# Re-timed software-pipeline schedule: order of the K/Q projection slots, the weight pieces and the rounding lags in a decoder layer

A Trainium2 kernel in raw Bass, reviewed for correctness before it was run.

## The reference

~~~python
import numpy as np
import jax
import jax.numpy as jnp
def _softmax(x, axis=-1):
    return jax.nn.softmax(x, axis=axis)
def _gelu(x):
    return jax.nn.gelu(x, approximate=True)
def _silu(x):
    return jax.nn.silu(x)
def _sigmoid(x):
    return jax.nn.sigmoid(x)
def _layernorm(x, axis=-1, eps=1e-05):
    m = jnp.mean(x, axis=axis, keepdims=True)
    v = jnp.var(x, axis=axis, keepdims=True)
    return (x - m) / jnp.sqrt(v + eps)
def _scatter_add(tgt, idx, src, axis=0):
    return tgt.at[idx].add(src)
def _segment_sum(src, seg, n):
    return jax.ops.segment_sum(src, seg, n)
kernel_name = 'mk_decoder_postln_d1_seqx_r8_d68129'
def setup_inputs(seed: int=0):
    np.random.seed(seed)
    _w = jnp.asarray
    def _rec_inputs():
        import jax
        import jax.numpy as jnp
        _rk = jax.random.key(seed)
        x = 7.22e-05 + 1 * jax.random.normal(jax.random.fold_in(_rk, 1), (4, 256, 256), jnp.float32)
        _lenS = 256 - jax.random.randint(jax.random.fold_in(_rk, 7), (4,), 0, max(1, 256 // 4) + 1, jnp.int32)
        _lenS2 = 256 - jax.random.randint(jax.random.fold_in(_rk, 8), (4,), 0, max(1, 256 // 4) + 1, jnp.int32)
        _ctx_1024P = jax.random.normal(jax.random.fold_in(_rk, 11), (4, 16, 128), jnp.float32)
        _ctx_1024c = jax.random.dirichlet(jax.random.fold_in(_rk, 511), 0.3 * jnp.ones((16,), jnp.float32), (4, 256))
        _ctx_1024t = jnp.einsum('bsk,bkd->bsd', _ctx_1024c, _ctx_1024P)
        _ctx_1024t = _ctx_1024t * jax.lax.rsqrt(jnp.mean(jnp.square(_ctx_1024t)) + 1e-12) * 0.953939
        ctx_1024 = 2.81802e-05 + 1.00001 * (_ctx_1024t + 0.3 * jax.random.normal(jax.random.fold_in(_rk, 611), (4, 256, 128), jnp.float32))
        return (x, ctx_1024)
    x, ctx_1024 = _rec_inputs()
    def _L0_attn_setup():
        import jax, jax.numpy as jnp
        import numpy as np
        B, T, C = (1, 512, 256)
        H, HK, D = (16, 4, 128)
        W = 128
        THETA = 10000.0
        def sine_table(features, length, max_timescale):
            fraction = jnp.arange(0, features, 2, dtype=jnp.float32) / features
            timescale = max_timescale ** fraction
            ang = jnp.arange(length, dtype=jnp.float32)[:, None] / timescale[None, :]
            ang = jnp.concatenate([ang, ang], axis=-1)
            return (jnp.sin(ang), jnp.cos(ang))
        def rotate_half(x):
            x1, x2 = jnp.split(x, 2, axis=-1)
            return jnp.concatenate([-x2, x1], axis=-1)
        def apply_rope(u, sin, cos):
            return u * cos[None, :, None, :] + rotate_half(u) * sin[None, :, None, :]
        key = jax.random.key(seed)
        ks = jax.random.split(key, 5)
        std = 0.02
        return {'x': jax.random.normal(ks[0], (B, T, C), jnp.float32), 'q_kernel': jax.random.normal(ks[1], (C, H * D), jnp.float32) * std, 'k_kernel': jax.random.normal(ks[2], (C, HK * D), jnp.float32) * std, 'v_kernel': jax.random.normal(ks[3], (C, HK * D), jnp.float32) * std, 'out_kernel': jax.random.normal(ks[4], (H * D, C), jnp.float32) * std}
    _L0_attn_all = _L0_attn_setup()
    _L0_attn_in = {k: v for k, v in _L0_attn_all.items() if k in ('q_kernel', 'k_kernel', 'v_kernel', 'out_kernel')}
    del _L0_attn_all
    def _L0_xattn_setup():
        import jax, jax.numpy as jnp
        import numpy as np
        key = jax.random.key(seed)
        ks = jax.random.split(key, 6)
        B, L, N, C, D = (8, 64, 256, 128, 128)
        return {'teacher_logits': jax.random.normal(ks[0], (B, L, N), dtype=jnp.float32), 'teacher_features': jax.random.normal(ks[1], (B, N, C), dtype=jnp.float32), 'Wq': jax.random.normal(ks[2], (D, C), dtype=jnp.float32) * (1.0 / np.sqrt(C)), 'bq': jnp.zeros((D,), dtype=jnp.float32), 'Wk': jax.random.normal(ks[3], (D, C), dtype=jnp.float32) * (1.0 / np.sqrt(C)), 'bk': jnp.zeros((D,), dtype=jnp.float32)}
    _L0_xattn_all = _L0_xattn_setup()
    _L0_xattn_in = {k: v for k, v in _L0_xattn_all.items() if k in ('Wq', 'bq', 'Wk', 'bk')}
    del _L0_xattn_all
    def _L0_ffn_setup():
        import jax, jax.numpy as jnp
        import numpy as np
        D_MODEL, D_FF, NS, NR, KR = (256, 176, 2, 16, 4)
        B, S = (4, 256)
        def _moe_forward(u, shared_w1, shared_b1, shared_w2, shared_b2, routed_w1, routed_b1, routed_w2, routed_b2, centroids, bias):
            b, s, d = u.shape
            flat = u.reshape(-1, d)
            T = flat.shape[0]
            h = jax.nn.relu(jnp.einsum('td,ndf->ntf', flat, shared_w1) + shared_b1[:, None, :])
            shared_out = jnp.einsum('ntf,nfd->td', h, shared_w2) + shared_b2.sum(0)
            out = flat + shared_out
            scores = jax.nn.sigmoid(flat @ centroids.T) + bias
            vals, idx = jax.lax.top_k(scores, KR)
            gating = jnp.zeros_like(scores).at[jnp.arange(T)[:, None], idx].set(vals)
            gating = gating / jnp.clip(gating.sum(-1, keepdims=True), 1e-08)
            def step(acc, ew):
                w1, b1, w2, b2, g = ew
                hj = jax.nn.relu(flat @ w1 + b1)
                yj = hj @ w2 + b2
                return (acc + yj * g[:, None], None)
            rout0 = jnp.zeros_like(flat)
            rout, _ = jax.lax.scan(step, rout0, (routed_w1, routed_b1, routed_w2, routed_b2, gating.T))
            return (out + rout).reshape(b, s, d)
        key = jax.random.key(seed)
        ks = jax.random.split(key, 10)
        s1 = 1.0 / np.sqrt(D_MODEL)
        s2 = 1.0 / np.sqrt(D_FF)
        return {'u': jax.random.normal(ks[0], (B, S, D_MODEL), dtype=jnp.float32), 'shared_w1': jax.random.normal(ks[1], (NS, D_MODEL, D_FF), dtype=jnp.float32) * s1, 'shared_b1': jnp.zeros((NS, D_FF), dtype=jnp.float32), 'shared_w2': jax.random.normal(ks[2], (NS, D_FF, D_MODEL), dtype=jnp.float32) * s2, 'shared_b2': jnp.zeros((NS, D_MODEL), dtype=jnp.float32), 'routed_w1': jax.random.normal(ks[3], (NR, D_MODEL, D_FF), dtype=jnp.float32) * s1, 'routed_b1': jnp.zeros((NR, D_FF), dtype=jnp.float32), 'routed_w2': jax.random.normal(ks[4], (NR, D_FF, D_MODEL), dtype=jnp.float32) * s2, 'routed_b2': jnp.zeros((NR, D_MODEL), dtype=jnp.float32), 'centroids': jax.random.normal(ks[5], (NR, D_MODEL), dtype=jnp.float32) * s1, 'bias': jnp.zeros((NR,), dtype=jnp.float32)}
    _L0_ffn_all = _L0_ffn_setup()
    _L0_ffn_in = {k: v for k, v in _L0_ffn_all.items() if k in ('shared_w1', 'shared_b1', 'shared_w2', 'shared_b2', 'routed_w1', 'routed_b1', 'routed_w2', 'routed_b2', 'centroids', 'bias')}
    del _L0_ffn_all
    return {'x': x, 'ctx_1024': ctx_1024, 'L0_attn_q_kernel': _L0_attn_in['q_kernel'], 'L0_attn_k_kernel': _L0_attn_in['k_kernel'], 'L0_attn_v_kernel': _L0_attn_in['v_kernel'], 'L0_attn_out_kernel': _L0_attn_in['out_kernel'], 'L0_xattn_Wq': _L0_xattn_in['Wq'], 'L0_xattn_bq': _L0_xattn_in['bq'], 'L0_xattn_Wk': _L0_xattn_in['Wk'], 'L0_xattn_bk': _L0_xattn_in['bk'], 'L0_ffn_shared_w1': _L0_ffn_in['shared_w1'], 'L0_ffn_shared_b1': _L0_ffn_in['shared_b1'], 'L0_ffn_shared_w2': _L0_ffn_in['shared_w2'], 'L0_ffn_shared_b2': _L0_ffn_in['shared_b2'], 'L0_ffn_routed_w1': _L0_ffn_in['routed_w1'], 'L0_ffn_routed_b1': _L0_ffn_in['routed_b1'], 'L0_ffn_routed_w2': _L0_ffn_in['routed_w2'], 'L0_ffn_routed_b2': _L0_ffn_in['routed_b2'], 'L0_ffn_centroids': _L0_ffn_in['centroids'], 'L0_ffn_bias': _L0_ffn_in['bias']}
def reference(x, ctx_1024, L0_attn_q_kernel, L0_attn_k_kernel, L0_attn_v_kernel, L0_attn_out_kernel, L0_xattn_Wq, L0_xattn_bq, L0_xattn_Wk, L0_xattn_bk, L0_ffn_shared_w1, L0_ffn_shared_b1, L0_ffn_shared_w2, L0_ffn_shared_b2, L0_ffn_routed_w1, L0_ffn_routed_b1, L0_ffn_routed_w2, L0_ffn_routed_b2, L0_ffn_centroids, L0_ffn_bias):
    import jax
    import jax.numpy as jnp
    def _L0_attn_ref(x, q_kernel, k_kernel, v_kernel, out_kernel):
        import jax, jax.numpy as jnp
        import numpy as np
        B, T, C = (1, 512, 256)
        H, HK, D = (16, 4, 128)
        W = 128
        THETA = 10000.0
        def sine_table(features, length, max_timescale):
            fraction = jnp.arange(0, features, 2, dtype=jnp.float32) / features
            timescale = max_timescale ** fraction
            ang = jnp.arange(length, dtype=jnp.float32)[:, None] / timescale[None, :]
            ang = jnp.concatenate([ang, ang], axis=-1)
            return (jnp.sin(ang), jnp.cos(ang))
        def rotate_half(x):
            x1, x2 = jnp.split(x, 2, axis=-1)
            return jnp.concatenate([-x2, x1], axis=-1)
        def apply_rope(u, sin, cos):
            return u * cos[None, :, None, :] + rotate_half(u) * sin[None, :, None, :]
        b, t, c = x.shape
        q = jnp.dot(x, q_kernel).reshape(b, t, H, D)
        k = jnp.dot(x, k_kernel).reshape(b, t, HK, D)
        v = jnp.dot(x, v_kernel).reshape(b, t, HK, D)
        sin, cos = sine_table(D, t, THETA)
        q = apply_rope(q, sin, cos)
        k = apply_rope(k, sin, cos)
        rep = H // HK
        k = jnp.repeat(k, rep, axis=2)
        v = jnp.repeat(v, rep, axis=2)
        nb = t // W
        qb = q.reshape(b, nb, W, H, D)
        kb = k.reshape(b, nb, W, H, D)
        vb = v.reshape(b, nb, W, H, D)
        pad = ((0, 0), (1, 0), (0, 0), (0, 0), (0, 0))
        kp = jnp.pad(kb, pad)
        vp = jnp.pad(vb, pad)
        kw = jnp.concatenate([kp[:, :-1], kp[:, 1:]], axis=2)
        vw = jnp.concatenate([vp[:, :-1], vp[:, 1:]], axis=2)
        scale = 1.0 / np.sqrt(D)
        scores = jnp.einsum('bnqhd,bnkhd->bnhqk', qb, kw).astype(jnp.float32) * scale
        p = jnp.arange(W)[:, None]
        j = jnp.arange(2 * W)[None, :]
        base = (j >= p) & (j <= p + W)
        blk = jnp.arange(nb)[:, None, None]
        mask = base[None] & ((blk > 0) | (j[None] >= W))
        scores = jnp.where(mask[None, :, None], scores, jnp.float32(-1e+30))
        probs = jax.nn.softmax(scores, axis=-1).astype(v.dtype)
        ob = jnp.einsum('bnhqk,bnkhd->bnqhd', probs, vw)
        out = ob.reshape(b, t, H * D)
        return jnp.dot(out, out_kernel)
    def _L0_xattn_ref(teacher_logits, teacher_features, Wq, bq, Wk, bk):
        import jax, jax.numpy as jnp
        import numpy as np
        query = jnp.einsum('bnc,dc->bnd', teacher_features, Wq) + bq
        key = jnp.einsum('bnc,dc->bnd', teacher_features, Wk) + bk
        energy = jnp.einsum('bnd,bmd->bnm', query, key)
        attention = jax.nn.softmax(energy, axis=-1)
        x_m = jnp.einsum('bln,bmn->blm', teacher_logits, attention)
        return x_m
    def _L0_ffn_ref(u, shared_w1, shared_b1, shared_w2, shared_b2, routed_w1, routed_b1, routed_w2, routed_b2, centroids, bias):
        import jax, jax.numpy as jnp
        import numpy as np
        D_MODEL, D_FF, NS, NR, KR = (256, 176, 2, 16, 4)
        B, S = (4, 256)
        def _moe_forward(u, shared_w1, shared_b1, shared_w2, shared_b2, routed_w1, routed_b1, routed_w2, routed_b2, centroids, bias):
            b, s, d = u.shape
            flat = u.reshape(-1, d)
            T = flat.shape[0]
            h = jax.nn.relu(jnp.einsum('td,ndf->ntf', flat, shared_w1) + shared_b1[:, None, :])
            shared_out = jnp.einsum('ntf,nfd->td', h, shared_w2) + shared_b2.sum(0)
            out = flat + shared_out
            scores = jax.nn.sigmoid(flat @ centroids.T) + bias
            vals, idx = jax.lax.top_k(scores, KR)
            gating = jnp.zeros_like(scores).at[jnp.arange(T)[:, None], idx].set(vals)
            gating = gating / jnp.clip(gating.sum(-1, keepdims=True), 1e-08)
            def step(acc, ew):
                w1, b1, w2, b2, g = ew
                hj = jax.nn.relu(flat @ w1 + b1)
                yj = hj @ w2 + b2
                return (acc + yj * g[:, None], None)
            rout0 = jnp.zeros_like(flat)
            rout, _ = jax.lax.scan(step, rout0, (routed_w1, routed_b1, routed_w2, routed_b2, gating.T))
            return (out + rout).reshape(b, s, d)
        return _moe_forward(u, shared_w1, shared_b1, shared_w2, shared_b2, routed_w1, routed_b1, routed_w2, routed_b2, centroids, bias)
    x = _layernorm(x + _L0_attn_ref(x, L0_attn_q_kernel, L0_attn_k_kernel, L0_attn_v_kernel, L0_attn_out_kernel), axis=-1)
    x = _layernorm(x + _L0_xattn_ref(x, ctx_1024, L0_xattn_Wq, L0_xattn_bq, L0_xattn_Wk, L0_xattn_bk), axis=-1)
    x = _layernorm(x + _L0_ffn_ref(x, L0_ffn_shared_w1, L0_ffn_shared_b1, L0_ffn_shared_w2, L0_ffn_shared_b2, L0_ffn_routed_w1, L0_ffn_routed_b1, L0_ffn_routed_w2, L0_ffn_routed_b2, L0_ffn_centroids, L0_ffn_bias), axis=-1)
    return x
_drawn_inputs = setup_inputs
def setup_inputs(seed=0):
    import zlib
    import numpy as np
    out = dict(_drawn_inputs(seed))
    spreads = {'L0_xattn_bq': (0.0, 0.1),
     'L0_xattn_bk': (0.0, 0.8),
     'L0_ffn_shared_b1': (0.0, 0.1),
     'L0_ffn_shared_b2': (0.0, 0.1),
     'L0_ffn_routed_b1': (0.0, 0.542),
     'L0_ffn_routed_b2': (0.0, 0.368),
     'L0_ffn_bias': (0.0, 0.1)}
    factors = {'L0_attn_q_kernel': 4.944, 'L0_attn_k_kernel': 5.504}
    for name, (base, spread) in spreads.items():
        noise = np.random.default_rng([zlib.crc32(name.encode()), seed]).standard_normal(out[name].shape)
        drawn = base * np.exp(spread * noise) if base else spread * noise
        out[name] = jnp.asarray(drawn.astype(out[name].dtype))
    for name, factor in factors.items():
        out[name] = (out[name] * factor).astype(out[name].dtype)
    return out
~~~

## The kernel before

This version passed the check below.

Parts that the change does not touch are left out, as marked.

~~~python
from contextlib import ExitStack
import itertools
import numpy as np
import concourse.bass as bass
from concourse import mybir
F32 = mybir.dt.float32
F32R = mybir.dt.float32r
ALU = mybir.AluOpType
ACT = mybir.ActivationFunctionType
AX = mybir.AxisListType
P = 128
B, T, C = 4, 256, 256
KC = C // P
TT = T // P
NT = B * TT
H, HK, D = 16, 4, 128
G = H // HK
W = 128
SCALE = float(1.0 / np.sqrt(D))
MASKED = -1e30
CX = 128
CROSS = 2 * D + 64
NS, NR, KR, FF = 2, 16, 4, 176
NE = NS + NR
F = NE * FF
NC = -(-F // P)
LAST = F - (NC - 1) * P
UNGATED = NS * FF // P
TOP = NC - 1
UP_COLS = LAST + NR
DOWN_ROWS = LAST + NR + NS
NI = 2 * NC
AFTER = 3
EPS = 1e-5
THETA = 10000.0
N = B * T
HALF = 512
NEVER = -3e38
FAR = 3e38
I32 = mybir.dt.int32
RSQRT_BITS = 0x5F3759DF
NEWTON = 3
NEWTON_STEPS = 2 + 3 * NEWTON
SLOT_AT = {"q0": -1.5, "k0": -1.25, "q1": -0.75, "q2": -0.5, "q3": 1.75,
           "k1": 2.75, "q4": 4.75, "v1": 5.5, "v0": 6.5, "q5": 7.25, "q6": 7.75, "q7": 11,
           "n": 25.5, "m0": 26.5, "m1": 26.75, "y": 29.35}
WINDOW = -2.5
def in_window(at):
    w = int((at - WINDOW) // H)
    return w, at - H * w
SLOTS = sorted(SLOT_AT, key=lambda s: in_window(SLOT_AT[s])[1])
NSLOT = len(SLOTS)
LATE = [s for s in SLOTS if in_window(SLOT_AT[s])[0] == 1]
FILLS = [(turn, s) for turn in range(B + 1) for s in SLOTS if (turn if s in LATE else turn < B)]
ROPES = [s for s in SLOTS if s[0] in "kq"]
NROPE = len(ROPES)
HALVED = [s for s in ROPES if s != "q7"]
SPLITS = [s for s in SLOTS if s[0] == "v"]
NSPLIT = len(SPLITS)
LAST_M = [s for s in SLOTS if s[0] == "m"][-1]
LAST_V = [s for s in SLOTS if s[0] == "v"][-1]
RING = 2
AHEAD = RING
WORK_AT = {
    "pe": {"score": 0, "slot": 0, "turn": 3, "values0": 7.25, "values1": 9, "out0": 9.25,
           "out1": 11},
    "act": {"next x": 11.6, "slot": 0, "high": 1.2, "exp": 0.74, "probs_hi": 3, "heads_hi0": 7.25, "heads_hi1": 9.25,
            "normed 1": 25.2, "normed 2": 28.95},
    "dve": {"slot": 0, "top": -0.5, "recip": 0.74, "probs_lo": 3, "heads_lo0": 7.25, "heads_lo1": 9,
            "residual": 22.75, "moments 1": 23, "moments 2": 26.75},
    "pool": {"next x": 11.7, "slot": 0, "low": 0.35, "normalise": 0.5, "norm 1": 22.75, "norm 2": 26.75, "keep": 28.75},
}
LATER = {"act": {"y": -0.05}, "dve": {"n": -0.5, "m0": -0.75, "m1": -0.25, "y": -0.25}}
PIECE_NAMES = ["q0", "k", "q1", "q2", "v", "q3", "o0", "o1", "o2", "o3"]
PIECE_AT = dict(zip(PIECE_NAMES, (-2.1, -2.05, -2.0, 2.2, 2.3, 5.4, 6.6, 8.1, 10.1, 12.1)))
ONCE_AT = {
    "pe": {"cross 0": -2.6, "cross 1": -2.4, "energy 0": -2.3, "energy 1": -2.25,
           "attT 0": 1.1, "energy 2": 2.2, "attT 1": 2.6, "energy 3": 3.3, "attT 2": 6.0, "attT 3": 6.9},
    "act": {"cross 0": -2.6, "x": -2.5, "cross 1": -2.4, "e_exp 0": -0.98, "e_exp 1": -0.4, "attT 0": 1.3,
            "attT 1": 2.75, "e_exp 2": 3.1, "e_exp 3": 4.1, "attT 2": 6.2, "attT 3": 7.1},
    "dve": {"cross 0": -2.6, "cross 1": -2.4, "e_top 0": -1.3, "e_top 1": -0.9, "e_rsum 0": -0.85, "e_rsum 1": 0.55,
            "e_top 2": 2.6, "e_rsum 2": 3.3, "e_top 3": 3.55, "e_rsum 3": 4.3},
    "pool": {"x": -2.45, "e_norm 0": -0.85, "e_norm 1": 0.6, "e_norm 2": 3.3, "e_norm 3": 4.4},
}
def window_order(engine):
    events = []
    for work, lag in WORK_AT[engine].items():
        if work in ("high", "low"):
            events += [(SLOT_AT[s] + lag, work, s) for s in HALVED]
        elif work == "slot":
            events += [(SLOT_AT[s] + lag + LATER.get(engine, {}).get(s, 0), work, s) for s in SLOTS if engine != "pool" or s in ROPES]
        elif work in ("residual", "keep") or " " in work:
            events.append((lag, work, 0))
        elif work[-1] in "01":
            events += [(G * g + lag, work, g) for g in range(HK)]
        else:
            events += [(h + lag, work, h) for h in range(H)]
    turns = [(in_window(at)[1], in_window(at)[0], work, of) for at, work, of in events]
    assert all(window in (0, 1) for _, window, _, _ in turns), engine
    turns += [(at, "once", name, 0) for name, at in ONCE_AT[engine].items()]
    if engine in ("act", "dve"):
        turns += [(PIECE_AT[name], "once", "piece", PIECE_NAMES.index(name)) for name in PIECE_NAMES]
    return [(window, work, of) for _, window, work, of in sorted(turns, key=lambda e: e[0])]
def take_turn(engine, b, windows, doers):
    for window, work, of in window_order(engine):
        if window not in windows:
            continue
        if window == "once":
            doers["once"](work, of)
        else:
            doers[work](b - window, of)
def slot_count(b, s):
    turn = b + (s in LATE)
    if isinstance(turn, int):
        return FILLS.index((turn, s)) + 1
    return NSLOT * turn - len(LATE) + SLOTS.index(s) + 1
def freed_count(b, s):
    turn, n = b + (s in LATE), SLOTS.index(s)
    if isinstance(turn, int):
        before = [i for i, (_, other) in enumerate(FILLS[:slot_count(b, s) - 1]) if (n - SLOTS.index(other)) % 2 == 0]
        return before[-1] + 1 if before else 0
    return NSLOT * turn - len(LATE) + n - 1
def rope_count(b, s):
    return NROPE * b + ROPES.index(s) + 1
def halved_count(b, s):
    return len(HALVED) * b + HALVED.index(s) + 1
def split_count(b, s):
    return NSPLIT * b + SPLITS.index(s) + 1
def head_count(b, h):
    return H * b + h + 1 + AHEAD
def place(engine, name):
    return ORDER[engine].index(name) + 1
def pv_count(b, g, blk):
    return 2 * HK * b + 2 * g + blk + 2
def half_of(i):
    return divmod(i, NC)
def rows_of(i):
    return LAST if i % NC == TOP else P
def up_cols(c):
    return UP_COLS if c == TOP else P
def down_rows(c):
    return DOWN_ROWS if c == TOP else P
def is_top(i):
    return i % NC == TOP
def nth_up(i):
    return i - i // NC
def step_of(u):
    return u + u // (NC - 1)
NU = 2 * (NC - 1)
def split_place(c):
    return 1 if c == TOP else c + 2
def gate_count(i):
    h, c = half_of(i)
    return h * (NC - UNGATED) + c - UNGATED + 1
def gate_parts(i):
    c = i % NC
    parts, row, end = [], max(c * P, NS * FF), c * P + rows_of(i)
    while row < end:
        expert = row // FF
        stop = min(end, (expert + 1) * FF)
        parts.append((expert - NS, row - c * P, stop - c * P))
        row = stop
    return parts
def down_count(i):
    return i + 1 - (i >= NC)
NORM_TILES = ((0, 4), (4, 6), (6, 7), (7, 8))
NORM_ORDER = [("stats", 0), ("var", 0), ("shift", 0), ("stats", 1), ("var", 1), ("stats", 2), ("shift", 1),
              ("var", 2), ("stats", 3), ("var", 3), ("shift", 2), ("shift", 3)]
STORED_BY_ACT = 6
BY_DVE = (0, 1, 7)
BY_ACT = (2, 3, 4, 5, 6)
def final_count(work, g):
    count = 0
    for w, n in NORM_ORDER:
        a, z = NORM_TILES[n]
        count += {"stats": z - a, "var": z - a, "shift": 2 if n < len(NORM_TILES) - 1 else 1}[w]
        if (w, n) == (work, g):
            return count
def gates_loaded(i):
    return 16 * sum(len(gate_parts(j)) for j in range(i % 3, i + 1, 3) if j % NC >= UNGATED)
def rope_tables():
    fraction = np.arange(0, D, 2, dtype=np.float32) / np.float32(D)
    timescale = np.float32(THETA) ** fraction
    angle = np.arange(T, dtype=np.float32)[:, None] / timescale[None, :]
    cos, sin = np.cos(angle).T, np.sin(angle).T
    cos_t = np.concatenate([cos, cos], 0)
    sin_t = np.concatenate([-sin, sin], 0)
    return cos_t, sin_t
def window_mask():
    p, j = np.arange(W)[:, None], np.arange(2 * W)[None, :]
    return np.where((j >= p) & (j <= p + W), np.float32(0), np.float32(MASKED)).astype(np.float32)
def decoder_layer(nc, x, xt, cross_0, cross_1, pieces, w1, w2, small, tables_c, ident_c, out, gates_d):
    es = ExitStack()
    with es:
        def sb(name, shape, dt=F32, where=es):
            return where.enter_context(nc.sbuf_tensor(name, shape, dt))
        def sem(name):
            return es.enter_context(nc.semaphore(name))
        bank = [es.enter_context(nc.psum_tensor(f"bank{i}", [P, HALF], F32)) for i in range(8)]
        proj_bank, score_bank, prob_bank = bank[0:2], bank[2:4], bank[4:6]
        pv_bank, attn_bank = bank[6], bank[7]
        ident = sb("ident", [P, P])
        res = sb("res", [P, NT, C])
        attT = sb("attT", [P, B, KC, T])
        xln = sb("xln", [P, TT, C])
        x1T = sb("x1T", [P, KC, T])
        moments = sb("moments", [P, TT, 2])
        bn = sb("bn", [P, TT, 6])
        var_eps = sb("var_eps", [P, TT])
        negated = sb("negated", [P, 2, TT])
        newton = sb("newton", [P, 3, TT])
        factor = sb("factor", [P, TT])
        unused = sb("unused", [P, 1])
        q_lo = sb("q_lo", [P, 4, 2, W], F32R)
        small_sb = sb("small_sb", [P, NC + NR])
        b1_cols, gbias_sb = small_sb[:, 0:NC], small_sb[:, NC:NC + NR]
        ntop = sb("ntop", [P, 2, 2])
        psums = sb("psums", [P, RING, 2])
        rsums = sb("rsums", [P, RING, 2])
        ln_stats = sb("ln_stats", [P, NT, 6])
        ln_mv = sb("ln_mv", [P, NT, 2])
        ln_eps = sb("ln_eps", [P, 1])
        ln_shift = sb("ln_shift", [P, NT])
        ln_std = sb("ln_std", [P, NT])
        ln_rstd = sb("ln_rstd", [P, NT])
        HT = NT // 2
        SC = NR + 4
        sig = sb("sig", [P, HT, NR])
        choice = sb("choice", [P, HT, SC])
        taken = sb("taken", [P, HT, SC])
        best = sb("best", [P, HT, 8])
        chosen = sb("chosen", [P, HT, NR])
        gate_sum = sb("gate_sum", [P, HT])
        gate_rsum = sb("gate_rsum", [P, HT])
        gates = sb("gates", [P, 2, LAST + HT * (NR + NS)])
        att = ExitStack()
        to_256 = sb("to_256", [P, 24])
        stage = sb("stage", [P, 4, 1024], F32, att)
        wq_hi = sb("wq_hi", [P, KC, H * D], F32R, att)
        wq_lo = sb("wq_lo", [P, KC, H * D], F32R, att)
        wk_hi = sb("wk_hi", [P, KC, HK * D], F32R, att)
        wk_lo = sb("wk_lo", [P, KC, HK * D], F32R, att)
        wv_hi = sb("wv_hi", [P, KC, HK * D], F32R, att)
        wv_lo = sb("wv_lo", [P, KC, HK * D], F32R, att)
        xraw = sb("xraw", [P, KC, T], F32, att)
        xT_hi = sb("xT_hi", [P, KC, T], F32R, att)
        xT_lo = sb("xT_lo", [P, KC, T], F32R, att)
        tables = sb("tables", [P, 2 * HALF], F32, att)
        cos_t, sin_t, mask = tables[:, 0:T], tables[:, T:2 * T], tables[:, 2 * T:2 * T + 2 * W]
        swapped = sb("swapped", [P, 2, HALF], F32, att)
        by_cos = sb("by_cos", [P, 2, HALF], F32, att)
        q_hi = sb("q_hi", [P, 4, 2, W], F32R, att)
        by_sin = swapped
        queryT = sb("queryT", [P, 4, 2, T], F32, att)
        keyT = sb("keyT", [P, HK, T], F32, att)
        scores = sb("scores", [P, 2, 3 * W], F32, att)
        probs = sb("probs", [P, RING, 3 * W], F32, att)
        nprobs = sb("nprobs", [P, RING, 3 * W], F32, att)
        v_hi = sb("v_hi", [P, TT, HK * D], F32R, att)
        v_lo = sb("v_lo", [P, TT, HK * D], F32R, att)
        pT_hi = sb("pT_hi", [P, 2, 3, G, W], F32R, att)
        pT_lo = sb("pT_lo", [P, 2, 3, G, W], F32R, att)
        oT_hi = sb("oT_hi", [P, 2, HALF], F32R, att)
        oT_lo = sb("oT_lo", [P, 2, HALF], F32R, att)
        cross = ExitStack()
        cross_sb = sb("cross_sb", [P, CROSS + N], F32, cross)
        xwT = cross_sb[:, 0:2 * D].rearrange("p (a d) -> p a d", a=2)
        xb_cols, ctxT = cross_sb[:, 2 * D:2 * D + 2], cross_sb[:, CROSS:CROSS + N]
        xqT = sb("xqT", [P, N], F32, cross)
        xkT = sb("xkT", [P, N], F32, cross)
        e_ntop = sb("e_ntop", [P, B, 2], F32, cross)
        e_exp = sb("e_exp", [P, B, 2, T], F32, cross)
        e_sum = sb("e_sum", [P, B, 2], F32, cross)
        e_rsum = sb("e_rsum", [P, B, 2], F32, cross)
# ... lines 275 to 290 left out
        EARLY = 9
# ... lines 292 to 302 left out
        GATE_ROWS = slice(LAST, LAST + NR + NS)
# ... lines 304 to 320 left out
        e_normed = sem("e_normed")
        pe, act, dve = sem("pe_step"), sem("act_step"), sem("dve_step")
        gates_out, ld_gates = sem("gates_out"), [sem(f"ld_gates{r}") for r in range(3)]
        top_up_done, logits_out, top_relu_done = sem("top_up_done"), sem("logits_out"), sem("top_relu_done")
# ... lines 325 to 343 left out
        PIECES = [by_name[name] for name in PIECE_NAMES]
        def piece_low(e, name):
            e.wait_ge(w_lo, PIECE_NAMES.index(name) + 1)
        def stage_view(n):
            return stage[:, n % 4, :].rearrange("p (k n) -> p k n", k=PIECES[n][2])
# ... lines 349 to 365 left out
        W_CHUNKS = ((0, UNGATED), (UNGATED, 8), (8, 16), (16, TOP), (TOP, NC))
# ... lines 367 to 372 left out
        Y_PLACE = [(6, 0), (6, 1), (7, 0), (7, 1), (0, 0), (0, 1), (1, 0), (5, 0)]
# ... lines 374 to 387 left out
        E_BANK = [6, 7, 6, 7]
# ... lines 389 to 391 left out
        def _(sp):
# ... lines 393 to 401 left out
            for n in range(4, len(PIECES)):
                piece_low(sp, PIECE_NAMES[n - 4])
                sp.dma_start(stage[:, n % 4, :], pieces[n]).then_inc(ld_stage[n % 4], 16)
            sp.dma_start(res[:], x_tiles).then_inc(ld_res, 16)
# ... lines 406 to 455 left out
        def _(e):
# ... lines 457 to 524 left out
            def down_tiles(i, tiles):
# ... lines 526 to 533 left out
                return mm
            def slot(b, s):
                n, kind, j = SLOTS.index(s), s[0], int(s[1:] or 0)
                o = proj_bank[n % 2]
# ... lines 538 to 591 left out
            def values(b, g, blk):
                e.wait_ge(pT_done, head_count(b, G * g + G - 1))
                e.wait_ge(emptied, slot_count(b, LAST_V))
                if isinstance(b, int) and b == 0 and g == 0 and blk == 0:
                    after("act", "attT 2")
                if not is_last(b, g, blk):
                    e.wait_ge(oT_done, pv_count(b, g, blk) - 1)
# ... lines 599 to 607 left out
            def project_out(b, g, blk):
                if isinstance(b, int) and b == 0 and g == 0 and blk == 0:
                    after("act", "attT 3")
                if g == 0 and blk == 0:
                    e.wait_ge(res_done, b + 1)
# ... lines 613 to 627 left out
            def after(engine, name):
                e.wait_ge({'act': act, 'dve': dve}[engine], place(engine, name))
            def once(work, of):
                if work[:-2] == "cross":
# ... lines 632 to 639 left out
                elif work[:-2] == "energy":
                    c = int(work[-1])
                    after("act", f"xqT {c // 2}"), after("dve", f"xkT {c // 2}")
                    if c < 2:
                        after("dve", f"xkT {c}")
                    else:
                        after("act", f"attT {c - 2}")
                    for t in range(TT):
                        r = slice(c * T + t * P, c * T + (t + 1) * P)
# ... lines 649 to 651 left out
                else:
# ... lines 653 to 660 left out
                    step(mm, work)
            doers = {"slot": slot, "score": score, "turn": turn, "once": once,
                     "values0": lambda b, g: values(b, g, 0), "values1": lambda b, g: values(b, g, 1),
                     "out0": lambda b, g: project_out(b, g, 0), "out1": lambda b, g: project_out(b, g, 1)}
            e.wait_ge(idle_set, 1)
            keep_busy(1)
            take_turn("pe", 0, (0, "once"), doers)
            piece_low(e, "o3")
            with e.Fori(1, B) as b:
                take_turn("pe", b, (0, 1), doers)
# ... lines 671 to 693 left out
            for i in range(NI - 3):
# ... lines 695 to 697 left out
                if i == 2:
                    e.wait_ge(top_relu_done, 1)
                    e.wait_ge(gatesT_done, 1)
                    slot(z, "n")
                if i == 4:
                    slot(z, "m0")
                    slot(z, "m1")
                if i == 8:
                    slot(z, "y")
                if i == 10:
                    up_top(1)
# ... lines 709 to 716 left out
        def _(e):
# ... lines 718 to 769 left out
            def split_x(b):
                e.wait_ge(ld_xt, 16 * (b + 1))
                nc.scalar.copy(xT_hi[:], xraw[:]).then_inc(x_hi_done, 1)
            def slot(b, s):
                n, kind, j = SLOTS.index(s), s[0], int(s[1:] or 0)
                if kind in "nm":
# ... lines 776 to 785 left out
                else:
# ... lines 787 to 791 left out
                    nc.scalar.copy(swapped[half:D, r % 2, :], o[0:half, :]).then_inc(swap_done, 1)
            def high(b, s):
                if isinstance(b, int) and b == 0:
                    return
# ... lines 796 to 811 left out
            def normed(b, which):
# ... lines 813 to 818 left out
                ins.then_inc(ln_done, 1)
            def probs_hi(b, h):
                e.wait_ge(turned, head_count(b, h))
                nc.scalar.copy(pT_hi[:, (h // G) % 2, :, h % G, :],
# ... lines 823 to 827 left out
            def step(ins, name):
                assert ORDER["act"][n[0]] == name, (ORDER["act"][n[0]], name)
                n[0] += 1
                ins.then_inc(act, 1)
            def after(name):
                e.wait_ge(pe, place("pe", name))
# ... lines 834 to 860 left out
            e.sem_inc(high_done, len(HALVED))
            doers = {"next x": lambda b, _: split_x(b + 1), "slot": slot, "high": high, "exp": softmax_exp, "probs_hi": probs_hi, "once": once,
                     "heads_hi0": lambda b, g: heads_hi(b, g, 0), "heads_hi1": lambda b, g: heads_hi(b, g, 1),
                     "normed 1": lambda b, _: normed(b, 0), "normed 2": lambda b, _: normed(b, 1)}
            take_turn("act", 0, (0, "once"), doers)
            with e.Fori(1, B - 1) as b:
                take_turn("act", b, (0, 1), doers)
            take_turn("act", B - 1, (0, 1), dict(doers, **{"next x": lambda b, _: None}))
            z = B - 1
            split(TOP)
            softmax_exp(z, 13)
            softmax_exp(z, 14)
            probs_hi(z, 11)
            e.wait_ge(ld_small, 16)
            top_out(0)
            probs_hi(z, 12)
            softmax_exp(z, 15)
            heads_hi(z, 2, 0)
            score_exp(0)
            split(0)
            probs_hi(z, 13)
            probs_hi(z, 14)
            heads_hi(z, 2, 1)
            split(1)
            probs_hi(z, 15)
            relu(0)
            split(2)
# ... lines 888 to 894 left out
            for u in range(2, NU):
# ... lines 896 to 907 left out
                if i == 11:
                    slot(z, "y")
                if i == 13:
                    top_out(1)
# ... lines 912 to 930 left out
        def _(e):
            low = lambda o, full, hi: nc.vector.tensor_tensor(o, full, hi.bitcast(F32), ALU.subtract)
            def piece(n):
                e.wait_ge(w_hi, n + 1)
                low(PIECES[n][1], stage_view(n), PIECES[n][0]).then_inc(w_lo, 1)
            def gate(i):
                if i % NC < UNGATED:
# ... lines 938 to 946 left out
            def hid_low(i):
                n = down_rows(i % NC)
                e.wait_ge(hid_hi_done, i + 1)
                low(hid_lo[0:n, i % 3, :], hid_of(i), hid_hi[0:n, i % 3, :]).then_inc(hid_done, 1)
            def twice(h, u):
                e.wait_ge(y_done, down_count(NC * h + u))
# ... lines 953 to 1002 left out
            def copy_gates(h):
# ... lines 1004 to 1006 left out
                nc.vector.tensor_copy(top_hid[h][GATE_ROWS, :], gates_bank[GATE_ROWS, :]).then_inc(gatesT_done, 1)
            def slot(b, s):
                n, kind, j = SLOTS.index(s), s[0], int(s[1:] or 0)
                o = proj_bank[n % 2]
                if kind == "y":
                    e.wait_ge(x2_hi_done, b + 1)
                    tokens = bass.ds(b * T, T)
                    low(x2T_lo[:, :, tokens], o[:].rearrange("p (k t) -> p k t", k=KC), x2T_hi[:, :, tokens]).then_inc(emptied, 1)
                    return
                if kind == "n":
# ... lines 1017 to 1023 left out
                if kind == "v":
                    e.wait_ge(split_hi, split_count(b, s))
                    low(v_lo[:, j, :], o[:], v_hi[:, j, :]).then_inc(emptied, 1)
                    return
                r = ROPES.index(s)
# ... lines 1029 to 1051 left out
            def probs_lo(b, h):
                e.wait_ge(pT_hi_done, head_count(b, h))
                g = (h // G) % 2
                low(pT_lo[:, g, :, h % G, :], prob_bank[h % 2][:, 0:3 * W].rearrange("p (k q) -> p k q", k=3),
                    pT_hi[:, g, :, h % G, :]).then_inc(pT_done, 1)
            def heads_lo(b, g, blk):
                e.wait_ge(oT_hi_done, pv_count(b, g, blk))
                low(oT_lo[:, blk, :], pv_of(b, g, blk)[:], oT_hi[:, blk, :]).then_inc(oT_done, 1)
            def residual(b, _):
                e.wait_ge(attn_done, b + 1)
# ... lines 1062 to 1095 left out
            def after_act(name):
                e.wait_ge(act, place("act", name))
            def once(work, of):
                if work == "piece":
# ... lines 1100 to 1116 left out
            for s in (oT_done, res_done):
                e.sem_inc(s, 1)
            doers = {"slot": slot, "top": mask_and_top, "recip": recip, "probs_lo": probs_lo, "once": once,
                     "heads_lo0": lambda b, g: heads_lo(b, g, 0), "heads_lo1": lambda b, g: heads_lo(b, g, 1),
                     "residual": residual, "moments 1": lambda b, _: moments_of(b, 0),
# ... lines 1122 to 1189 left out
            for u in range(2, NU):
# ... lines 1191 to 1200 left out
                if i == 5:
                    slot(z, "n")
                if i == 7:
                    slot(z, "m0")
                    slot(z, "m1")
                    moments_of(z, 1)
                if i == 11:
                    slot(z, "y")
                if i == 15:
                    sigmoid(1)
# ... lines 1211 to 1237 left out
        def _(e):
            def slot(b, s):
                if s[0] not in "kq":
                    return
# ... lines 1242 to 1246 left out
            def low_parts(b, s):
# ... lines 1248 to 1255 left out
                ins.then_inc(low_done, 1)
            def normalise(b, h):
                u = h % RING
                e.wait_ge(rsum_done, head_count(b, h))
# ... lines 1260 to 1272 left out
            def split_low(c):
                up_low(c)
                down_low(c)
            def keep(b, _):
                e.wait_ge(ln_done, 2 * b + 2)
                e.sem_inc(pool_passed, 1)
# ... lines 1279 to 1314 left out
            e.sem_inc(low_done, len(HALVED))
            doers = {"next x": lambda b, _: x_low(b + 1), "once": once, "slot": slot, "low": low_parts, "normalise": normalise, "keep": keep, "norm 1": lambda b, _: layer_norm(b, 0),
                     "norm 2": lambda b, _: layer_norm(b, 1)}
            take_turn("pool", 0, (0, "once"), doers)
            with e.Fori(1, B - 1) as b:
                take_turn("pool", b, (0, 1), doers)
            take_turn("pool", B - 1, (0, 1), dict(doers, **{"next x": lambda b, _: None}))
            z = B - 1
            up_low(TOP)
            normalise(z, 13)
            normalise(z, 14)
            normalise(z, 15)
            down_low(TOP)
            for c in range(6):
# ... lines 1329 to 1333 left out
            for c in range(11, 13):
                split_low(c)
            keep(z, 0)
            for c in range(13, TOP):
                split_low(c)
def once_order(engine, steps):
    return [n for w in sorted(ONCE_AT[engine], key=ONCE_AT[engine].get) for n in steps.get(w, [w])]
ORDER = {
    "pe": once_order("pe", {f"cross {h}": [f"xp {a} {h}" for a in range(2)] for h in range(2)}),
    "act": once_order("act", {"x": [], **{f"cross {h}": [f"xqT {h}"] for h in range(2)}}),
    "dve": once_order("dve", {f"cross {h}": [f"xkT {h}"] for h in range(2)}),
}
def laid_out(inputs):
# ... lines 1347 to 1364 left out
    pieces = np.stack([w.reshape(-1, P, w.shape[1]).transpose(1, 0, 2).reshape(P, -1)
                       for w in (rows_of_piece[name] for name in PIECE_NAMES)])
    return {"x": x, "xt": xt, "cross_0": cross_0, "cross_1": ctx_t[:, HALF:], "pieces": pieces, "w1": w1, "w2": w2, "small": small,
            "tables_c": np.concatenate([cos_c, sin_c, window_mask()], 1), "ident_c": np.eye(P, dtype=np.float32)}
def kernel(**inputs):
# ... lines 1370 to 1373 left out
    for name, a in laid_out(inputs).items():
        a = np.ascontiguousarray(a)
        arrays[f"in_{name}"] = a
        args.append(nc.dram_tensor(f"in_{name}", a.shape, mybir.dt.from_np(a.dtype), kind="ExternalInput").ap())
    out = nc.dram_tensor("out", (B, T, C), F32, kind="ExternalOutput").ap()
    gates_d = nc.dram_tensor("gates_d", (2, NR, HALF), F32, kind="Internal").ap()
# ... lines 1380 to 1383 left out
~~~

## The change

The change projects the first key slot ahead of the first query slot in every batch, so that rotated keys are ready earlier for the scores. The weight pieces follow suit: the key weights become piece 0 and the first query weights piece 1. The ScalarE rounding of rotated tiles moves slightly earlier. The GpSimd low part moves to just after it, so GpSimd does other work instead of waiting there.

~~~diff
--- before.py
+++ after.py
@@ -40,9 +40,9 @@
 I32 = mybir.dt.int32
 RSQRT_BITS = 0x5F3759DF
 NEWTON = 3
 NEWTON_STEPS = 2 + 3 * NEWTON
-SLOT_AT = {"q0": -1.5, "k0": -1.25, "q1": -0.75, "q2": -0.5, "q3": 1.75,
+SLOT_AT = {"q0": -1.7, "k0": -2.2, "q1": -0.75, "q2": -0.5, "q3": 1.75,
            "k1": 2.75, "q4": 4.75, "v1": 5.5, "v0": 6.5, "q5": 7.25, "q6": 7.75, "q7": 11,
            "n": 25.5, "m0": 26.5, "m1": 26.75, "y": 29.35}
 WINDOW = -2.5
 def in_window(at):
@@ -63,16 +63,16 @@
 AHEAD = RING
 WORK_AT = {
     "pe": {"score": 0, "slot": 0, "turn": 3, "values0": 7.25, "values1": 9, "out0": 9.25,
            "out1": 11},
-    "act": {"next x": 11.6, "slot": 0, "high": 1.2, "exp": 0.74, "probs_hi": 3, "heads_hi0": 7.25, "heads_hi1": 9.25,
+    "act": {"next x": 11.6, "slot": 0, "high": 1.1, "exp": 0.74, "probs_hi": 3, "heads_hi0": 7.25, "heads_hi1": 9.25,
             "normed 1": 25.2, "normed 2": 28.95},
     "dve": {"slot": 0, "top": -0.5, "recip": 0.74, "probs_lo": 3, "heads_lo0": 7.25, "heads_lo1": 9,
             "residual": 22.75, "moments 1": 23, "moments 2": 26.75},
-    "pool": {"next x": 11.7, "slot": 0, "low": 0.35, "normalise": 0.5, "norm 1": 22.75, "norm 2": 26.75, "keep": 28.75},
+    "pool": {"next x": 11.7, "slot": 0, "low": 1.2, "normalise": 0.5, "norm 1": 22.75, "norm 2": 26.75, "keep": 28.75},
 }
 LATER = {"act": {"y": -0.05}, "dve": {"n": -0.5, "m0": -0.75, "m1": -0.25, "y": -0.25}}
-PIECE_NAMES = ["q0", "k", "q1", "q2", "v", "q3", "o0", "o1", "o2", "o3"]
+PIECE_NAMES = ["k", "q0", "q1", "q2", "v", "q3", "o0", "o1", "o2", "o3"]
 PIECE_AT = dict(zip(PIECE_NAMES, (-2.1, -2.05, -2.0, 2.2, 2.3, 5.4, 6.6, 8.1, 10.1, 12.1)))
 ONCE_AT = {
     "pe": {"cross 0": -2.6, "cross 1": -2.4, "energy 0": -2.3, "energy 1": -2.25,
            "attT 0": 1.1, "energy 2": 2.2, "attT 1": 2.6, "energy 3": 3.3, "attT 2": 6.0, "attT 3": 6.9},
~~~

## The check

The check is the build for the chip, then a run in the instruction-level simulator with its race detector on. The run must end, and the outputs must be finite and agree with the reference within bounds. The ways it can end:

A. it passes
B. a data race: two accesses to the same memory (SBUF, PSUM or DRAM) that nothing orders, a PSUM bank conflict among them
C. a semaphore race: a wait that different increments can meet, or an increment or clear that is not ordered with a wait and can change what the wait sees
D. deadlock or hang: instructions wait on each other for ever, whether the build finds the cycle, the simulator stops, or the run times out
E. NaN or inf turns up in an output or on the way
F. wrong values: finite, but they differ from the reference by more than the check allows
G. a read of memory that was never written or still holds another tile's data, or an access out of bounds
H. the build refuses the kernel: no space, an operand or instruction that the hardware rules do not allow, or a check of the builder such as low-precision accumulation
I. the chip stops the program with an error

## The review, before the run

TensorE, ScalarE, VectorE and GpSimd take their program order from sorted time keys, so each moved key has to be checked per engine, in turn 0 and in the loops.

**New slot order.** All of `k0` (-2.2), `q0` (-1.7), `q1` (-0.75) and `q2` (-0.5) fall in window 0. `SLOTS` now begins `k0, q0, q1, ...`. Only indices 0 and 1 are exchanged; every later index and bank parity is unchanged.

**Turn 0, where "once" work is merged in (least trusted).** `PIECE_AT` still puts the first three pieces at -2.1, -2.05 and -2.0. `window_order` adds those pieces to ScalarE and VectorE.
- ScalarE before: `cross 0` -2.6, `x` -2.5, `cross 1` -2.4, three pieces, then slot `q0` at -1.5.
- ScalarE after: `cross 0`, `x`, `cross 1`, **slot `k0` at -2.2**, piece `k` at -2.1, piece `q0`, piece `q1`, slot `q0` at -1.7.
- VectorE after: `cross 0`, `cross 1`, **slot `k0` at -2.2**, then piece `k` at -2.1. `LATER` has no entry for `k0` on either engine.

ScalarE's rope slot ends in `nc.scalar.copy(swapped[half:D, r % 2, :], o[0:half, :])`. It reads the projection bank, so it must wait for TensorE to finish `k0`.

That projection multiplies by `wk_hi` and `wk_lo`. VectorE's `piece` does `e.wait_ge(w_hi, n + 1)`, then writes the low part and raises `w_lo`. The high part comes from ScalarE's share of the same piece. TensorE's slot body is partly hidden, but it needs both parts and so should wait on `piece_low` for `k`, that is `w_lo >= 1`.

The cycle in batch 0:
- ScalarE at slot `k0` waits for TensorE's `k0` projection.
- TensorE at slot `k0` waits for `w_lo >= 1`.
- VectorE cannot raise `w_lo` until `w_hi >= 1`, and it is itself held in its own slot `k0`.
- `w_hi` is raised by ScalarE's piece `k`, the next item in ScalarE's queue behind the blocked slot.

No other engine rounds the pieces. SP's reload of stage 0 also waits on `w_lo`, through `piece_low(sp, PIECE_NAMES[n - 4])`. The old code avoided this because its earliest slot, -1.5, came after all three early pieces. Moving `k` to piece 0 does not help, because -2.1 is still later than -2.2.

An escape would need TensorE to read raw weights from `stage`. That is unlikely, since the reload of `stage` waits only on `w_lo` and not on TensorE.

**Checked and found safe.**
- Piece renaming: `PIECES`, the stacked `pieces` array, `stage_view`, `ld_stage[n % 4]` and `piece_low` all derive from `PIECE_NAMES`, so the data and counts move together.
- `slot_count`, `rope_count` and `halved_count` follow the new order. In turn 0, `freed_count` gives 0 for `k0` and `q0`, then 1 for `q1`.
- Turn 1 `k0` waits only for `emptied >= 11`, while bank 0 was last filled by `q7`, which is fill 12. It now precedes score 14 on TensorE. `values1` of group 1 at 13 still waits for `oT_done >= 4`, raised by `heads_lo0` at 11.25, after VectorE's `q7` slot at 11.
- `xT_hi` is rewritten at 11.6, after ScalarE's `q7` slot at 11, the last use of x in a batch.
- `keyT`: `k0` of the next batch replaces heads 0 and 1, while the outstanding scores 14 and 15 read key head 3.
- High and low lags: on GpSimd, low `q0` ties with slot `q2` at -0.5, and the stable sort puts the slot first. `q0` and `q2` share `swapped[:, 1]`, but low works from the finished rotated tile. Batch 0 skips high and presets both counters.
- No moved event crosses a window edge, so the handwritten tail is unaffected.
- Numerics, shapes and dtypes do not change.

Chances: A 4%, B 1%, C 1%, D 91%, E 0%, F 1%, G 1%, H 1%, I 0%.

Forecast: D.

## The result

The version deadlocked.

~~~text
DeadlockException: Deadlock detected!
simulate(): machine quiescent with 32 timeline(s) still parked — deadlock:
  core 0 I-2587: parked on SemWait { wait: SyncWait { sync_type: semaphore, id: 112, ant_name: Some("projected"), wait_mode: sem_ge_imm, wait_value: Some(1), wait_reg: None }, receive_overhead_ns: 8 }
  core 0 I-2588: parked on DeviceAcquire { device: Engine { engine: Activation, component: WAIT_STAGE }, role: OTHER, parts: DeviceParts { mask: 65535, mode: 0 } }
  core 0 I-2590: parked on DeviceAcquire { device: Engine { engine: Activation, component: WAIT_STAGE }, role: OTHER, parts: DeviceParts { mask: 65535, mode: 0 } }
  core 0 I-2592: parked on DeviceAcquire { device: Engine { engine: Activation, component: WAIT_STAGE }, role: OTHER, parts: DeviceParts { mask: 65535, mode: 0 } }
  core 0 I-2594: parked on DeviceAcquire { device: Engine { engine: Activation, component: WAIT_STAGE }, role: OTHER, parts: DeviceParts { mask: 65535, mode: 0 } }
  core 0 I-2596: parked on DeviceAcquire { device: Engine { engine: Activation, component: WAIT_STAGE }, role: OTHER, parts: DeviceParts { mask: 65535, mode: 0 } }
  core 0 I-2597: parked on DeviceAcquire { device: Engine { engine: Activation, component: WAIT_STAGE }, role: OTHER, parts: DeviceParts { mask: 65535, mode: 0 } }
  core 0 I-2599: parked on DeviceAcquire { device: Engine { engine: Activation, component: WAIT_STAGE }, role: OTHER, parts: DeviceParts { mask: 65535, mode: 0 } }
  core 0 I-2600: parked on DeviceAcquire { device: Engine { engine: Activation, component: WAIT_STAGE }, role: OTHER, parts: DeviceParts { mask: 65535, mode: 0 } }
  core 0 I-262: parked on SemWait { wait: SyncWait { sync_type: semaphore, id: 111, ant_name: Some("w_lo"), wait_mode: sem_ge_imm, wait_value: Some(1), wait_reg: None }, receive_overhead_ns: 12 }
  core 0 I-3714: parked on SemWait { wait: SyncWait { sync_type: semaphore, id: 116, ant_name: Some("swap_done"), wait_mode: sem_ge_imm, wait_value: Some(1), wait_reg: None }, receive_overhead_ns: 7 }
  core 0 I-3715: parked on DeviceAcquire { device: Engine { engine: DVE, component: WAIT_STAGE }, role: OTHER, parts: DeviceParts { mask: 65535, mode: 0 } }
  core 0 I-3717: parked on DeviceAcquire { device: Engine { engine: DVE, component: WAIT_STAGE }, role: OTHER, parts: DeviceParts { mask: 65535, mode: 0 } }
  core 0 I-3719: parked on DeviceAcquire { device: Engine { engine: DVE, component: WAIT_STAGE }, role: OTHER, parts: DeviceParts { mask: 65535, mode: 0 } }
[cut]
~~~

## The repair

A later version passed the same check. Against the failing version:

~~~diff
--- before.py
+++ after.py
@@ -66,19 +66,19 @@
            "out1": 11},
     "act": {"next x": 11.6, "slot": 0, "high": 1.1, "exp": 0.74, "probs_hi": 3, "heads_hi0": 7.25, "heads_hi1": 9.25,
             "normed 1": 25.2, "normed 2": 28.95},
     "dve": {"slot": 0, "top": -0.5, "recip": 0.74, "probs_lo": 3, "heads_lo0": 7.25, "heads_lo1": 9,
             "residual": 22.75, "moments 1": 23, "moments 2": 26.75},
     "pool": {"next x": 11.7, "slot": 0, "low": 1.2, "normalise": 0.5, "norm 1": 22.75, "norm 2": 26.75, "keep": 28.75},
 }
 LATER = {"act": {"y": -0.05}, "dve": {"n": -0.5, "m0": -0.75, "m1": -0.25, "y": -0.25}}
 PIECE_NAMES = ["k", "q0", "q1", "q2", "v", "q3", "o0", "o1", "o2", "o3"]
-PIECE_AT = dict(zip(PIECE_NAMES, (-2.1, -2.05, -2.0, 2.2, 2.3, 5.4, 6.6, 8.1, 10.1, 12.1)))
+PIECE_AT = dict(zip(PIECE_NAMES, (-2.38, -2.36, -2.34, 2.2, 2.3, 5.4, 6.6, 8.1, 10.1, 12.1)))
 ONCE_AT = {
     "pe": {"cross 0": -2.6, "cross 1": -2.4, "energy 0": -2.3, "energy 1": -2.25,
            "attT 0": 1.1, "energy 2": 2.2, "attT 1": 2.6, "energy 3": 3.3, "attT 2": 6.0, "attT 3": 6.9},
     "act": {"cross 0": -2.6, "x": -2.5, "cross 1": -2.4, "e_exp 0": -0.98, "e_exp 1": -0.4, "attT 0": 1.3,
             "attT 1": 2.75, "e_exp 2": 3.1, "e_exp 3": 4.1, "attT 2": 6.2, "attT 3": 7.1},
     "dve": {"cross 0": -2.6, "cross 1": -2.4, "e_top 0": -1.3, "e_top 1": -0.9, "e_rsum 0": -0.85, "e_rsum 1": 0.55,
             "e_top 2": 2.6, "e_rsum 2": 3.3, "e_top 3": 3.55, "e_rsum 3": 4.3},
     "pool": {"x": -2.45, "e_norm 0": -0.85, "e_norm 1": 0.6, "e_norm 2": 3.3, "e_norm 3": 4.4},
 }
~~~

## Why

**The fault.** Two lines disagree. `SLOT_AT` was changed to put `"k0"` at -2.2. `PIECE_AT` still gives the first three pieces (-2.1, -2.05, -2.0), so the key weights, now piece 0, are rounded at -2.1. `window_order` sorts each engine's work by these keys. ScalarE and VectorE therefore each meet slot `k0` before the piece that rounds its weights.

**Code order in turn 0, around the fault.**
- ScalarE: `cross 0` (-2.6), `x` (-2.5), `cross 1` (-2.4), slot `k0` (-2.2), piece `k` (-2.1), piece `q0`, piece `q1`, slot `q0` (-1.7).
- VectorE: `cross 0`, `cross 1`, slot `k0` (-2.2), piece `k` (-2.1), then the others.
- TensorE: `cross 0`, `cross 1`, `energy 0` (-2.3), `energy 1` (-2.25), slot `k0` (-2.2). In the lines printed, the two energies ask only for `xqT` and `xkT` steps, which lie ahead of slot `k0` on ScalarE and VectorE, so they are no obstacle.

**The cycle.**
1. ScalarE is in slot `k0` and waits for `projected >= 1` (I-2587). Eight later instructions are parked behind it for the Activation wait stage. Its piece `k`, which should raise `w_hi`, comes later in its program order.
2. VectorE is in slot `k0` and waits for `swap_done >= 1` (I-3714). ScalarE raises that semaphore in its rope slot, on `nc.scalar.copy(swapped[half:D, r % 2, :], o[0:half, :]).then_inc(swap_done, 1)`, which lies behind I-2587.
3. VectorE's piece `k` holds `low(PIECES[n][1], stage_view(n), PIECES[n][0]).then_inc(w_lo, 1)`. It stands behind VectorE's slot `k0`, so `w_lo` stays 0.
4. TensorE's projection of `k0` should need `w_lo >= 1` before it can raise `projected`. That closes the ring.

The ring is closed twice. `w_hi` is stuck behind ScalarE's slot, and `w_lo` is stuck behind VectorE's own slot. Moving the pieces on only one of the two engines would not free it.

**The repair.** Its single changed line moves the three early pieces to -2.38, -2.36 and -2.34. That is after `cross 1` (-2.4) and before `k0` (-2.2). Both engines now round `k`, `q0` and `q1` before any slot, so `w_hi` and `w_lo` can rise without waiting for any projection slot. `projected` and then `swap_done` follow. This is a cure, because it restores the order of producer before consumer that the old times gave (-2.0 before -1.5). No check is relaxed.

The exchange of `k` and `q0` in `PIECE_NAMES`, the `high` lag of 1.1, the `low` lag of 1.2 and `q0` at -1.7 all stand unchanged in the passing version. None of them is the cause by itself. Putting `k0` back after -2.0 should also remove the cycle (not run).

**Not settled.** I-262, parked on `w_lo >= 1`, names no engine. It may be TensorE's wait, or SP's `piece_low(sp, PIECE_NAMES[n - 4])` at n = 4, which needs the same value. TensorE's slot body and the ScalarE line that raises `w_hi` are left out above, and the tool's list is cut. TensorE's link in the ring is therefore inferred from `projected` staying at 0 and from the repair.

## On a chip

A chip should hang as well (not run): the waits form a ring in each engine's own program order, and the ScalarE and VectorE queues are strict FIFO. The Trainium skill, "Debugging Trainium Hangs", lists an unsatisfiable set of semaphore waits among the usual causes of a hang, which ends in an execution timeout.

## The review in hindsight

The review named the cause and the right letter. The deciding step was to write out the sorted ScalarE and VectorE queues for turn 0 with the once-only pieces merged in, which showed "slot `k0` at -2.2, piece `k` at -2.1". The tool's `projected >= 1` on Activation matches its first link exactly. The `swap_done >= 1` on DVE matches its remark that VectorE is "itself held in its own slot `k0`".

It rightly marked TensorE's wait as an inference, and it asked what escape could exist before settling.

One small gap remains. It never laid out TensorE's own queue. `energy 0` (-2.3) and `energy 1` (-2.25) stand just ahead of `k0` there, and their waits should have been shown to be met before placing TensorE at `k0`. The result does not change.

## What to carry to other kernels

When program order comes from sorting time keys, moving a consumer earlier means checking its key against the key of every producer that it needs, on each engine that holds both. Write out the first turn with the once-only work merged in, because that is where set-up work can fall behind its user. Renumbering a producer to come first in its list moves it only to the list's first time (here from -2.05 to -2.1), which can still be too late. An in-order engine parked on a wait also withholds every increment that stands behind that wait.
